# A change to a kernel

A Trainium2 kernel in raw Bass. Each change is traced through the code before it is run; then its result is given, and at the end why.

## The inputs

From the reference program:

~~~python
kernel_name = 'mk_xattn_ffn_d4_seqx_r4_65e585'
~~~

The reference program's inputs, by name, type and shape:

~~~text
x: float32 [8, 512, 256]
ctx_1024: float32 [8, 512, 256]
mask_BxSxS2_ik0: int32 [8, 512, 512]
mask_Bx1xSxS2_ik1: int32 [8, 1, 512, 512]
mask_SxS2_bk1: bool [512, 512]
L0_xattn_wq: float32 [256, 256]
L0_xattn_bq: float32 [256]
L0_xattn_wk: float32 [256, 256]
L0_xattn_bk: float32 [256]
L0_xattn_wv: float32 [256, 256]
L0_xattn_bv: float32 [256]
L0_xattn_wo: float32 [256, 256]
L0_xattn_bo: float32 [256]
L0_ffn_w1: float32 [1024, 256]
L0_ffn_conv_w: float32 [1024, 1, 3]
L0_ffn_conv_b: float32 [1024]
L0_ffn_w2: float32 [256, 1024]
L1_xattn_adj: float32 [512, 512]
L1_xattn_Wq: float32 [256, 256]
L1_xattn_bq: float32 [256]
L1_xattn_Wk: float32 [256, 256]
L1_xattn_bk: float32 [256]
L1_xattn_Wv: float32 [256, 256]
L1_xattn_bv: float32 [256]
L1_xattn_Wo: float32 [256, 256]
L1_xattn_bo: float32 [256]
L1_ffn_W_exp: float32 [256, 1024]
L1_ffn_b_exp: float32 [1024]
L1_ffn_up_weights: float32 [10, 512, 2, 2]
L1_ffn_up_bias: float32 [1024]
L1_ffn_down_weights: float32 [10, 512, 2, 2]
L1_ffn_W_con: float32 [1024, 256]
L1_ffn_b_con: float32 [256]
L1_ffn_down_bias: float32 [256]
L2_xattn_Wq: float32 [256, 256]
L2_xattn_bq: float32 [256]
L2_xattn_Wk: float32 [256, 256]
L2_xattn_bk: float32 [256]
L2_xattn_Wv: float32 [256, 256]
L2_xattn_bv: float32 [256]
L2_xattn_Er: float32 [512, 16]
L2_ffn_kernel: bfloat16 [256, 256]
L2_ffn_input_scale: float32 [1]
L2_ffn_kernel_scale: float32 [1]
L2_ffn_bias: bfloat16 [256]
L3_xattn_Wq: float32 [256, 256]
L3_xattn_bq: float32 [256]
L3_xattn_Wk: float32 [256, 256]
L3_xattn_bk: float32 [256]
L3_xattn_Wv: float32 [256, 256]
L3_xattn_bv: float32 [256]
L3_xattn_Wo: float32 [256, 256]
L3_xattn_bo: float32 [256]
L3_ffn_Ws: float32 [256, 8]
L3_ffn_bs: float32 [8]
L3_ffn_W1: float32 [8, 256, 1024]
L3_ffn_b1: float32 [8, 1024]
L3_ffn_W2: float32 [8, 1024, 256]
L3_ffn_b2: float32 [8, 256]
~~~

## The kernel

This version passes the check below. Parts that the changes do not touch are left out, as marked.

~~~python
import concourse.bass as bass
import numpy as np
from concourse import mybir
from contextlib import ExitStack
F32 = mybir.dt.float32
BF16 = mybir.dt.bfloat16
I32 = mybir.dt.int32
U8 = mybir.dt.uint8
U32 = mybir.dt.uint32
ALU = mybir.AluOpType
ACT = mybir.ActivationFunctionType
AX = mybir.AxisListType
P = 128
B, S, D = 8, 512, 256
TILES = B * S // P
TPB = S // P
DC = D // P
# ... lines 18 to 33 left out
def masked_attention(nc, x_sb, ident, ident_bf, ctxT_dram, w, layer, mask, maskT, adj=None, adjT=None):
# ... lines 35 to 48 left out
        def sb(name, shape, dt):
            return ctx.enter_context(nc.sbuf_tensor(f + name, shape, dt))
        def pb(name, shape, dt):
            return ctx.enter_context(nc.psum_tensor(f + name, shape, dt))
        def sem(name):
            return stage_semaphore(nc, sems_used, f + name)
        wq_sb, wk_sb, wv_sb, wo_sb = [sb(n, [P, DC, D], F32) for n in ("wq", "wk", "wv", "wo")]
        bq_sb, bk_sb = sb("bq", [P, DC], F32), sb("bk", [P, DC], F32)
# ... lines 57 to 63 left out
        xn = sb("xn", [P, TPB, D], F32)
# ... lines 65 to 75 left out
        stats = sb("stats", [P, TPB, 6], F32)
        moments = sb("moments", [P, TPB, 2], F32)
        rstd = sb("rstd", [P, TPB, 1], F32)
        minus_half = sb("minus_half", [P, TPB, 1], F32)
        NB = 2 if every_mask else 1
        bias = sb("bias", [P, NB, TPB, S], BD)
# ... lines 82 to 102 left out
        stats_done = sem("stats_done")
        ln_step = sem("ln_step")
        rstd_ready = sem("rstd_ready")
        xn_ready = sem("xn_ready")
# ... lines 107 to 112 left out
        apart_pe, apart_dve, apart_pool = sem("apart_pe"), sem("apart_dve"), sem("apart_pool")
        apart_act = sem("apart_act")
# ... lines 115 to 666 left out
def relative_attention(nc, x_sb, ident, ident_bf, ctxT_dram, w, layer, er):
# ... lines 668 to 681 left out
    with ctx:
        def sb(name, shape, dt):
            return ctx.enter_context(nc.sbuf_tensor(f + name, shape, dt))
        def pb(name, shape, dt):
            return ctx.enter_context(nc.psum_tensor(f + name, shape, dt))
        def sem(name):
            return stage_semaphore(nc, sems_used, f + name)
        wq_sb, wk_sb, wv_sb = [sb(n, [P, DC, D], F32) for n in ("wq", "wk", "wv")]
        bq_sb, bk_sb = sb("bq", [P, DC], F32), sb("bk", [P, DC], F32)
# ... lines 691 to 703 left out
        xn = qk32[:, :, :].rearrange("p c (t n) -> p (c t) n", n=D)
# ... lines 705 to 709 left out
        stats = sb("stats", [P, TPB, 6], F32)
        moments = sb("moments", [P, TPB, 2], F32)
        rstd = sb("rstd", [P, TPB, 1], F32)
        minus_half = sb("minus_half", [P, TPB, 1], F32)
        RING = P * GH * S
# ... lines 715 to 717 left out
        t_ps = pb("t_ps", [P, 2, TPB, P], F32)
# ... lines 719 to 726 left out
        stats_done = sem("stats_done")
        ln_step = sem("ln_step")
        rstd_ready = sem("rstd_ready")
        xn_ready = sem("xn_ready")
# ... lines 731 to 734 left out
        apart_pe, apart_dve, apart_pool = sem("apart_pe"), sem("apart_dve"), sem("apart_pool")
        apart_act = sem("apart_act")
# ... lines 737 to 911 left out
        def dve_positions(dve, b, par, positions, plan):
            for p in positions:
# ... lines 914 to 923 left out
                if has(b, s):
# ... lines 925 to 929 left out
                    for i in range(2):
                        unit = x * GH + 2 * half + i
                        dve.wait_ge(qk_done, unit + 1).then_inc(apart_dve, 1)
                        nc.vector.tensor_tensor_reduce(
                            out=scores[p % NP][:, i, 0:n], in0=qk_ps[i][:, 0:n],
                            in1=rel_in[s % NI][:, (2 * half + i) * n:(2 * half + i + 1) * n],
                            scale=-1.0, scalar=3.4028235e38, op0=ALU.add, op1=ALU.min,
# ... lines 937 to 941 left out
        def act_shared(act, n, kind, i, base, b, par):
# ... lines 943 to 952 left out
            nc.scalar.activation(qk32[:, i, :], front_ps[:, :], ACT.Identity,
                                 bias=(bq_sb if which == 0 else bk_sb)[:, i:i + 1],
                                 scale=0.25 if which == 0 else 1.0).then_inc(front_read, 1)
        def act_positions(act, b, par, positions, plan):
            for p in positions:
# ... lines 958 to 976 left out
                if has(b, u // 2):
                    _, _, n = block_of(u // 2)
                    for i in range(2):
                        act.wait_ge(scored, (b * HALVES + u) * 2 + i + 1)
                        nc.scalar.activation(scores[u % NP][:, i, 0:n], scores[u % NP][:, i, 0:n], ACT.Exp,
                                             bias=nmax[:, u % NP, i:i + 1], scale=-1.0).then_inc(exp_done, 1)
# ... lines 983 to 1046 left out
        def sp_frame(sp, b, par):
            after, then = has(b, 0) and has(b + 1, 0), has(b + 2, 0)
# ... lines 1049 to 1089 left out
        def _(pool):
            nc.gpsimd.memset(minus_half[:, :, :], -0.5).then_inc(ones_set, 1)
            nc.gpsimd.memset(v_aug[:, :, :, :, HD:HD + 1], 1.0).then_inc(ones_set, 1)
            pool_norm(pool, 0)
            pool.wait_ge(rstd_ready, 1)
# ... lines 1095 to 1098 left out
            nc.gpsimd.tensor_tensor(er_sb, er_sb, hi, ALU.subtract).then_inc(er_step, 1)
# ... lines 1100 to 1102 left out
            nc.gpsimd.tensor_tensor(lo, er_sb, mid, ALU.subtract).then_inc(er_split, 1)
# ... lines 1104 to 1131 left out
        def _(dve):
# ... lines 1133 to 1143 left out
            with dve.Fori(0, STEADY // 2) as twice:
                for k in range(2):
                    dve_positions(dve, twice * 2 + 1 + k, 1 - k, range(HALVES), PLAN)
# ... lines 1147 to 1150 left out
        def _(act):
            for n, (kind, i) in enumerate(FIRST):
                if (kind, i) == ("k", 0):
                    act.wait_ge(key_weights_in, 2 * 16)
                if (kind, i) == ("q", 0):
                    act.wait_ge(weights_in, loads())
                    nc.scalar.activation(bq_sb[:, :], bq_sb[:, :], ACT.Copy, scale=0.25).then_inc(bq_scaled, 1)
                    act.wait_ge(bq_scaled, 1)
                act_shared(act, n, kind, i, 0, -2, 0)
            act_positions(act, -1, 1, range(START, HALVES), plan_of(-1))
            act_positions(act, 0, 0, range(HALVES), plan_of(0))
            with act.Fori(0, STEADY // 2) as twice:
                for k in range(2):
                    act_positions(act, twice * 2 + 1 + k, 1 - k, range(HALVES), PLAN)
            for b in range(STEADY + 1, B):
                act_positions(act, b, b % 2, range(HALVES), plan_of(b))
            act_positions(act, B, 0, range(END), plan_of(B))
    end_stage(nc, sems_used)
MAGIC = 12582912.0
HID = 1024
HC = HID // P
def norm_buffers(sb):
# ... lines 1173 to 1178 stand in the diff
        def sb(name, shape, dt):
            return ctx.enter_context(nc.sbuf_tensor("B_" + name, shape, dt))
        def pb(name, shape, dt):
            return ctx.enter_context(nc.psum_tensor("B_" + name, shape, dt))
        def sem(name):
            return stage_semaphore(nc, sems_used, "B_" + name)
        w1_in, w2_in = sb("w1_in", [P, DC, HID], F32), sb("w2_in", [P, HC, D], F32)
        w1_q, w2_q = sb("w1_q", [P, DC, HID], BF16), sb("w2_q", [P, HC, D], BF16)
# ... lines 1187 to 1233 stand in the diff
            def inv_std(bn):
                pool.wait_ge(stats_done, bn + 1).then_inc(apart_pool, 1)
# ... lines 1236 to 1432 stand in the diff
    FAR = 3
    PAIRS = HC // 2
    COLS = D + 1
    ctx = ExitStack()
    sems_used = []
    with ctx:
        def sb(name, shape, dt):
            return ctx.enter_context(nc.sbuf_tensor("U_" + name, shape, dt))
        def pb(name, shape, dt):
            return ctx.enter_context(nc.psum_tensor("U_" + name, shape, dt))
        def sem(name):
            return stage_semaphore(nc, sems_used, "U_" + name)
        PATH = HC * 2 * ((1 << NEAR) - 1)
        up_path_sb, dn_path_sb = sb("up_path", [P, PATH], F32), sb("dn_path", [P, PATH], F32)
        up_mat, dn_mat = sb("up_mat", [P, 2, HID], F32), sb("dn_mat", [P, 2, HID], F32)
# ... lines 1448 to 1453 left out
        rows_up = sb("rows_up", [P, DC, HID], F32)
# ... lines 1455 to 1458 left out
        stats, moments, rstd, minus_half = norm_buffers(sb)
        xn, xnT = sb("xn", [P, TPB, D], F32), sb("xnT", [P, DC, S], F32)
        hid = sb("hid", [P, HC, S], F32)
        xT_ps = [pb(f"xT_ps{i}", [P, S], F32) for i in range(2)]
        h_ps = [pb(f"h_ps{i}", [P, S], F32) for i in range(2)]
        y_ps = [pb(f"y_ps{i}", [P, S], F32) for i in range(2)]
        w_ps = [pb(f"w_ps{i}", [P, S], F32) for i in range(2)]
        (up_here, exp_here, dn_here, con_here, out_here, const_set, up_step, dn_step, u_done, u_read, up_mul, up_add,
         dn_mul, dn_add, bias_set, rows_T, rows_ready, z_done, z_ready, stats_step, stats_done,
         rstd_step, rstd_ready, xn_ready, biased, xT_done, xT_ready, h_done, gelu_done, y_done, y_read, apart,
         apart_pool, ob_ready) = (
            sem(n) for n in ("up_here", "exp_here", "dn_here", "con_here", "out_here", "const_set", "up_step", "dn_step",
                             "u_done", "u_read", "up_mul", "up_add", "dn_mul", "dn_add", "bias_set", "rows_T", "rows_ready",
# ... lines 1472 to 1495 left out
        def _(pool):
            nc.gpsimd.memset(minus_half[:, :, :], -0.5).then_inc(const_set, 1)
            pool.wait_ge(const_set, 1)
            def front(bn, first):
                pool.wait_ge(stats_done, bn + 1).then_inc(apart_pool, 1)
                nc.gpsimd.tensor_scalar(rstd[:, :, :], moments[:, :, 1:2], EPS, None, ALU.add).then_inc(rstd_step, 1)
                pool.wait_ge(rstd_step, bn + 1)
                nc.gpsimd.tensor_tensor(rstd[:, :, :], rstd[:, :, :], minus_half[:, :, :], ALU.pow).then_inc(rstd_ready, 1)
# ... lines 1504 to 1509 left out
                pool.wait_ge(xn_ready, bn + 1)
# ... lines 1511 to 1516 left out
        def _(pe):
            pe.wait_ge(up_step, NEAR)
            pe.wait_ge(exp_here, 16 * 4)
            for i, ps in enumerate((*h_ps, *y_ps)):
# ... lines 1521 to 1524 left out
                last.then_inc(u_done, 1)
# ... lines 1526 to 1528 left out
            last.then_inc(u_done, 1)
            def xT(bn):
                pe.wait_ge(xn_ready, bn + 1)
# ... lines 1532 to 1559 left out
            def body(b, front, first=False):
                pe.wait_ge(xT_ready, (b + 1) * DC)
                for c in range(HC):
# ... lines 1563 to 1567 left out
                    last.then_inc(h_done, 1)
# ... lines 1569 to 1573 left out
                for t in range(TPB):
                    if not (first and t < 2):
                        pe.wait_ge(y_read, b * TPB + t - 1)
# ... lines 1577 to 1579 left out
                    last.then_inc(y_done, 1)
# ... lines 1581 to 1585 left out
        def _(dve):
# ... lines 1587 to 1616 left out
            def stats_of(bn):
                for t in range(TPB):
                    last = nc.vector.bn_stats(stats[:, t, :], x_sb[:, bass.ds(bn * TPB + t, 1), :])
                last.then_inc(stats_step, 1)
                dve.wait_ge(stats_step, bn + 1).then_inc(apart, 1)
                for t in range(TPB):
                    last = nc.vector.bn_aggr(moments[:, t, :], stats[:, t, :])
                last.then_inc(stats_done, 1)
# ... lines 1625 to 1681 left out
        def _(act):
            act.wait_ge(con_here, 16 * 2)
            for kk in range(PAIRS):
                a, _ = far_blocks(FAR - 1, kk)
                for r in range(2):
                    nc.scalar.activation(dn_prod[:, r, kk, :], dn_cols[:, 0, a, :], ACT.Copy,
                                         scale=dn_far_sb[:, FAR - 1, r, kk:kk + 1]).then_inc(dn_mul, 1)
# ... lines 1689 to 1708 left out
            def body(b):
                for c in range(HC):
                    act.wait_ge(h_done, b * HC + c + 1)
                    nc.scalar.activation(hid[:, c, :], h_ps[c % 2][:, :], ACT.Gelu, bias=hid_bias[:, c:c + 1]).then_inc(gelu_done, 1)
# ... lines 1713 to 1718 left out
def ffn_fp8(nc, x_sb, ident_bf, kern, s_in, s_k, bias):
    ctx = ExitStack()
    sems_used = []
    with ctx:
        def sb(name, shape, dt):
            return ctx.enter_context(nc.sbuf_tensor("F_" + name, shape, dt))
        def pb(name, shape, dt):
            return ctx.enter_context(nc.psum_tensor("F_" + name, shape, dt))
        def sem(name):
            return stage_semaphore(nc, sems_used, "F_" + name)
# ... lines 1729 to 1731 left out
        scales = sb("scales", [P, 2], F32)
# ... lines 1733 to 1735 left out
        stats, moments, rstd, minus_half = norm_buffers(sb)
        xb = sb("xb", [P, 2, TPB, D], BF16)
        v, m, g = (sb(n, [P, TPB * D], F32) for n in ("v", "m", "g"))
        xq = sb("xq", [P, 2, TPB, D], BF16)
        xqT = sb("xqT", [P, 2, DC, S], BF16)
        yb = sb("yb", [P, 2, D], BF16)
        yb2 = sb("yb2", [P, 2, D], BF16)
        t_ps = pb("t_ps", [P, DC, S], BF16)
        y_ps = [pb(f"y_ps{i}", [P, S], F32) for i in range(2)]
        (loaded, const_set, k_step, k_ready, stats_step, stats_done, rstd_step, rstd_ready, xb_ready, v_step, xq_ready, xqT_done,
         xqT_ready, y_done, y_read, y_bf, y_added, apart, apart_pool) = (
            sem(n) for n in ("loaded", "const_set", "k_step", "k_ready", "stats_step", "stats_done", "rstd_step", "rstd_ready",
                             "xb_ready", "v_step", "xq_ready", "xqT_done", "xqT_ready", "y_done", "y_read", "y_bf", "y_added",
                             "apart", "apart_pool"))
# ... lines 1750 to 1781 left out
            def body(b):
                pe.wait_ge(xq_ready, b + 1)
                for c in range(DC):
                    for t in range(TPB):
                        last = nc.tensor.transpose(t_ps[:, c, t * P:(t + 1) * P], xq[:, b % 2, t, c * P:(c + 1) * P], ident_bf[:, :])
                last.then_inc(xqT_done, 1)
                pe.wait_ge(xqT_ready, b + 1)
                for t in range(TPB):
                    if b * TPB + t >= 2:
                        pe.wait_ge(y_bf, b * TPB + t - 1)
                    for c in range(DC):
                        last = nc.tensor.matmul(y_ps[t % 2][:, 0:D], xqT[:, b % 2, c, t * P:(t + 1) * P], k_q[:, c, :],
                                                start=c == 0, stop=c == DC - 1)
                    last.then_inc(y_done, 1)
# ... lines 1796 to 1806 left out
            def rows(bn):
                for t in range(TPB):
                    last = nc.vector.bn_stats(stats[:, t, :], x_sb[:, bn * TPB + t, :])
                last.then_inc(stats_step, 1)
                dve.wait_ge(stats_step, bn + 1)
                for t in range(TPB):
                    last = nc.vector.bn_aggr(moments[:, t, :], stats[:, t, :])
                last.then_inc(stats_done, 1)
                dve.wait_ge(rstd_ready, bn + 1)
                for t in range(TPB):
                    last = nc.vector.tensor_scalar(xb[:, bn % 2, t, :], x_sb[:, bn * TPB + t, :],
                                                   moments[:, t, 0:1], rstd[:, t, :], ALU.subtract, ALU.mult)
                last.then_inc(xb_ready, 1)
                dve.wait_ge(xb_ready, bn + 1)
                if bn:
                    dve.wait_ge(xq_ready, bn)
                k = bn * R_STEPS
                nc.vector.tensor_scalar(v[:, :], xb[:, bn % 2, :, :].rearrange("p t n -> p (t n)"), inv[:, 0:1], None, ALU.mult).then_inc(v_step, 1)
                dve.wait_ge(v_step, k + 1)
                round_fp8(dve, v[:, :], m[:, :], g[:, :], xq[:, bn % 2, :, :].rearrange("p t n -> p (t n)"), v_step, k + 1, xq_ready)
# ... lines 1827 to 1860 left out
        def sb(name, shape, dt):
            return ctx.enter_context(nc.sbuf_tensor("M_" + name, shape, dt))
        def pb(name, shape, dt):
            return ctx.enter_context(nc.psum_tensor("M_" + name, shape, dt))
        def sem(name):
            return stage_semaphore(nc, sems_used, "M_" + name)
        TE = TILES * EX
        xn_dram = nc.dram_tensor("M_xn_dram", [B * S, D], F32)
        out_rows = out.rearrange("b s d -> (b s) d") if len(out.shape) == 3 else out
        wr = sb("wr", [P, DC, EX], F32)
        br = sb("br", [P, TPB, EX], F32)
        stats, moments, rstd, minus_half = norm_buffers(sb)
        xn, xnT = sb("xn", [P, 2, TPB, D], F32), sb("xnT", [P, DC, S], F32)
# ... lines 1874 to 1901 left out
        rows = sb("rows", [P, CT, D], F32)
# ... lines 1903 to 1905 left out
        t_ps = [pb(f"t_ps{i}", [P, S], F32) for i in range(2)]
        lg_ps = pb("lg_ps", [P, TPB, EX], F32)
        c_ps = pb("c_ps", [P, 2, EX * TILES], F32)
        h_ps = [pb(f"h_ps{i}", [P, S], F32) for i in range(2)]
        y_ps = [pb(f"y_ps{i}", [P, S], F32) for i in range(2)]
# ... lines 1911 to 1944 left out
            nc.gpsimd.iota(tile_i[:, :, :], pattern=[[0, EX], [1, TILES]], base=0, channel_multiplier=0).then_inc(g("consts"), 1)
# ... lines 1946 to 1954 left out
                nc.gpsimd.tensor_scalar(rstd[:, :, :], moments[:, :, 1:2], EPS, None, ALU.add).then_inc(g("rstd_step"), 1)
                pool.wait_ge(g("rstd_step"), b + 1)
                nc.gpsimd.tensor_tensor(rstd[:, :, :], rstd[:, :, :], minus_half[:, :, :], ALU.pow).then_inc(g("rstd_ready"), 1)
# ... lines 1958 to 2200 left out
                    nc.vector.tensor_tensor(res[:, t, :], y_ps[t % 2][:, 0:D], b2_bc[:, e, :], ALU.add).then_inc(g("y_read"), 1)
# ... lines 2202 to 2237 left out
        x_sb = ctx.enter_context(nc.sbuf_tensor("x_sb", [P, TILES, D], F32))
        ident = ctx.enter_context(nc.sbuf_tensor("ident", [P, P], F32))
# ... lines 2240 to 2266 left out
        return c(np.concatenate(found, axis=1))
# ... lines 2268 to 2272 left out
        return c(np.concatenate(found, axis=1))
# ... lines 2274 to 2319 left out
~~~

## The check

Each version is built for the chip and then run in the instruction-level simulator with its race detector on. The run must end, and the outputs must be finite and agree with the reference within bounds. A version can fail by a data race, a semaphore race, a deadlock, NaN or inf, wrong values, a read of memory that it has not written, or a refusal by the build. The simulator fills memory that was never written with NaN and refuses most reads of bytes that still belong to an earlier tile.

## Change 1, to the kernel above

~~~diff
--- before.py
+++ after.py
@@ -1173,6 +1173,8 @@
     return (sb("stats", [P, TPB, 6], F32), sb("moments", [P, TPB, 2], F32),
             sb("rstd", [P, TPB, 1], F32), sb("minus_half", [P, TPB, 1], F32))
 def ffn_bitnet(nc, x_sb, ident, ident_bf, w1T, w2T, conv_w, conv_b):
+    LAG = 3
+    RING = 4
     ctx = ExitStack()
     sems_used = []
     with ctx:
@@ -1187,47 +1189,57 @@
         abs_sum, mean_w, scale_w = (sb(n, [P, 2], F32) for n in ("abs_sum", "mean_w", "scale_w"))
         ones = sb("ones", [P, P], F32)
         taps, conv_bias = sb("taps", [P, HC, 3], F32), sb("conv_bias", [P, HC], F32)
+        tap_diag = sb("tap_diag", [P, HC, 3, P], F32)
         stats, moments, rstd, minus_half = norm_buffers(sb)
         xn = sb("xn", [P, TPB, D], F32)
         xq = sb("xq", [P, TPB, D], BF16)
         xqT = sb("xqT", [P, 2, DC, S], BF16)
-        amax, inv1, sc1 = (sb(n, [P, 2, TPB], F32) for n in ("amax", "inv1", "sc1"))
+        amax, inv1, sc1 = (sb(n, [P, TPB], F32) for n in ("amax", "inv1", "sc1"))
         diag = sb("diag", [P, TPB, P], F32)
         inv_bc = sb("inv_bc", [P, 2, S], F32)
         hs = sb("hs", [P, 2, S + 2], F32)
-        cv = sb("cv", [P, 2, S], F32)
-        act_out = sb("act_out", [P, HC, S], F32)
-        peak = sb("peak", [P, S], F32)
-        amax2, inv2, sc2 = (sb(n, [P, TPB], F32) for n in ("amax2", "inv2", "sc2"))
+        act_out = sb("act_out", [P, 2, HC, S], F32)
+        sizes, peak = sb("sizes", [P, 2, S], F32), sb("peak", [P, 2, S], F32)
+        amax2, sc2 = sb("amax2", [P, TPB], F32), sb("sc2", [P, TPB], F32)
+        inv2 = sb("inv2", [P, 2, TPB], F32)
         diag2 = sb("diag2", [P, TPB, P], F32)
-        sc_bc = sb("sc_bc", [P, S], F32)
-        hq = sb("hq", [P, HC, S], BF16)
+        sc_bc = sb("sc_bc", [P, 2, S], F32)
+        hq = sb("hq", [P, RING, S], BF16)
+        h_ps = [pb(f"h_ps{i}", [P, S], F32) for i in range(2)]
+        cv_ps = [pb(f"cv_ps{i}", [P, S], F32) for i in range(2)]
         t_ps = pb("t_ps", [P, DC, S], BF16)
-        bc_ps = pb("bc_ps", [P, S], F32)
-        h_ps = [pb(f"h_ps{i}", [P, S], F32) for i in range(2)]
-        peak_ps = pb("peak_ps", [P, TPB, P], F32)
-        y_ps = [pb(f"y_ps{i}", [P, S], F32) for i in range(2)]
-        loaded, consts, w_step, w_sum, apart, apart_pool = (sem(n) for n in ("loaded", "consts", "w_step", "w_sum", "apart", "apart_pool"))
-        stats_step, stats_done, rstd_step, rstd_ready, xn_ready, q_step = (
-            sem(n) for n in ("stats_step", "stats_done", "rstd_step", "rstd_ready", "xn_ready", "q_step"))
-        xq_ready, xqT_done, xqT_ready, bc_done, bc_ready = (
-            sem(n) for n in ("xq_ready", "xqT_done", "xqT_ready", "bc_done", "bc_ready"))
-        h_done, h_scaled, tap1, tap0, tap2, silu_done, peak_step = (
-            sem(n) for n in ("h_done", "h_scaled", "tap1", "tap0", "tap2", "silu_done", "peak_step"))
-        peak_done, sc_step, diag_ready, sc_done, sc_ready, u_done, hq_ready, y_done, y_read, w_ready = (
-            sem(n) for n in ("peak_done", "sc_step", "diag_ready", "sc_done", "sc_ready", "u_done", "hq_ready", "y_done", "y_read", "w_ready"))
+        misc_ps = pb("misc_ps", [P, TPB, P], F32)
+        y_ps = pb("y_ps", [P, TPB, D], F32)
+        w1_here, w2_here, taps_here = sem("w1_here"), sem("w2_here"), sem("taps_here")
+        consts, w_step, w_sum, w_ready = sem("consts"), sem("w_step"), sem("w_sum"), sem("w_ready")
+        taps_scaled, tap_diags = sem("taps_scaled"), sem("tap_diags")
+        apart_dve, apart_pool, apart_act, apart_pe = sem("apart_dve"), sem("apart_pool"), sem("apart_act"), sem("apart_pe")
+        stats_step, stats_done, rstd_step, rstd_ready = (sem(n) for n in ("stats_step", "stats_done", "rstd_step", "rstd_ready"))
+        xn_ready, q_step, inv1_ready, diag_ready = (sem(n) for n in ("xn_ready", "q_step", "inv1_ready", "diag_ready"))
+        xq_ready, xqT_done, xqT_ready = sem("xq_ready"), sem("xqT_done"), sem("xqT_ready")
+        inv_done, inv_ready = sem("inv_done"), sem("inv_ready")
+        h_done, h_scaled, conv_done, silu_done, folded = (sem(n) for n in ("h_done", "h_scaled", "conv_done", "silu_done", "folded"))
+        size_done = sem("size_done")
+        peak_turned, sc_step, sc2_ready, diag2_ready = (sem(n) for n in ("peak_turned", "sc_step", "sc2_ready", "diag2_ready"))
+        sc_done, sc_ready, u_done, hq_ready, y_done, y_read = (
+            sem(n) for n in ("sc_done", "sc_ready", "u_done", "hq_ready", "y_done", "y_read"))
+        def exists(b):
+            return not isinstance(b, int) or 0 <= b < B
+        def unit(b, c):
+            return b * HC + c
+        def quantised(b, par, c, lag):
+            return (b - 1, 1 - par, c - lag) if c >= lag else (b - 2, par, c - lag + HC)
         block = ctx.enter_context(nc.Block())
         @block.sync
         def _(sp):
-            sp.dma_start(w1_in[:, :, :], w1T.rearrange("(c p) n -> p c n", p=P)).then_inc(loaded, 16)
-            sp.dma_start(w2_in[:, :, :], w2T.rearrange("(c p) n -> p c n", p=P)).then_inc(loaded, 16)
-            sp.dma_start(taps[:, :, :], conv_w).then_inc(loaded, 16)
-            sp.dma_start(conv_bias[:, :], conv_b).then_inc(loaded, 16)
-        LN_STEPS, Q_STEPS = 1, 6
+            sp.dma_start(w1_in[:, :, :], w1T.rearrange("(c p) n -> p c n", p=P)).then_inc(w1_here, 16)
+            sp.dma_start(taps[:, :, :], conv_w).then_inc(taps_here, 16)
+            sp.dma_start(conv_bias[:, :], conv_b).then_inc(taps_here, 16)
+            sp.dma_start(w2_in[:, :, :], w2T.rearrange("(c p) n -> p c n", p=P)).then_inc(w2_here, 16)
         @block.gpsimd
         def _(pool):
+            nc.gpsimd.memset(minus_half[:, :, :], -0.5).then_inc(consts, 1)
             nc.gpsimd.memset(ones[:, :], 1.0).then_inc(consts, 1)
-            nc.gpsimd.memset(minus_half[:, :, :], -0.5).then_inc(consts, 1)
             nc.gpsimd.memset(hs[:, :, 0:1], 0.0).then_inc(consts, 1)
             nc.gpsimd.memset(hs[:, :, S + 1:S + 2], 0.0).then_inc(consts, 1)
             pool.wait_ge(consts, 4)
@@ -1236,197 +1248,263 @@
                 nc.gpsimd.tensor_scalar(rstd[:, :, :], moments[:, :, 1:2], EPS, None, ALU.add).then_inc(rstd_step, 1)
                 pool.wait_ge(rstd_step, bn + 1)
                 nc.gpsimd.tensor_tensor(rstd[:, :, :], rstd[:, :, :], minus_half[:, :, :], ALU.pow).then_inc(rstd_ready, 1)
-            inv_std(0)
-            def body(b, front):
-                if front:
-                    inv_std(b + 1)
-                pool.wait_ge(sc_ready, b + 1)
-                for c in range(HC):
-                    nc.gpsimd.tensor_tensor(act_out[:, c, :], act_out[:, c, :], sc_bc[:, :], ALU.mult).then_inc(u_done, 1)
-            with pool.Fori(0, B - 1) as b:
-                body(b, True)
-            body(B - 1, False)
+            with pool.Fori(0, B) as b:
+                inv_std(b)
+        def frames(engine, frame):
+            frame(-1, 1, range(HC))
+            frame(0, 0, range(HC))
+            frame(1, 1, range(HC))
+            with engine.Fori(0, (B - 4) // 2) as twice:
+                for k in range(2):
+                    frame(twice * 2 + 2 + k, k, range(HC))
+            frame(B - 2, 0, range(HC))
+            frame(B - 1, 1, range(HC))
+            frame(B, 0, range(HC))
+            frame(B + 1, 1, range(LAG + 2))
         @block.tensor
         def _(pe):
-            pe.wait_ge(w_step, 2)
-            pe.wait_ge(consts, 1)
-            nc.tensor.matmul(peak_ps[:, 0, 0:2], ones[:, :], abs_sum[:, :], start=True, stop=True).then_inc(w_sum, 1)
+            pe.wait_ge(consts, 2)
+            for k in range(2):
+                pe.wait_ge(w_step, k + 1)
+                nc.tensor.matmul(misc_ps[:, 0, k:k + 1], ones[:, :], abs_sum[:, k:k + 1], start=True, stop=True).then_inc(w_sum, 1)
+            def project(b, par, c):
+                if c == 0:
+                    pe.wait_ge(xqT_ready, b + 1)
+                if not isinstance(b, int) or unit(b, c) >= 2:
+                    pe.wait_ge(h_scaled, unit(b, c) - 1).then_inc(apart_pe, 1)
+                if isinstance(b, int) and unit(b, c) == 0:
+                    pe.wait_ge(w_ready, 1)
+                for k in range(DC):
+                    last = nc.tensor.matmul(h_ps[c % 2][:, :], w1_q[:, k, c * P:(c + 1) * P], xqT[:, par, k, :],
+                                            start=k == 0, stop=k == DC - 1)
+                last.then_inc(h_done, 1)
+            def convolve(b, c):
+                if isinstance(b, int) and unit(b, c) == 0:
+                    pe.wait_ge(tap_diags, 1)
+                pe.wait_ge(h_scaled, unit(b, c) + 1).then_inc(apart_pe, 1)
+                if not isinstance(b, int) or unit(b, c) >= 2:
+                    pe.wait_ge(silu_done, unit(b, c) - 1)
+                for k in range(3):
+                    last = nc.tensor.matmul(cv_ps[c % 2][:, :], tap_diag[:, c, k, :], hs[:, c % 2, k:k + S],
+                                            start=k == 0, stop=k == 2)
+                last.then_inc(conv_done, 1)
             def rows_in(bn):
                 pe.wait_ge(xq_ready, bn + 1)
                 for c in range(DC):
                     for t in range(TPB):
                         last = nc.tensor.transpose(t_ps[:, c, t * P:(t + 1) * P], xq[:, t, c * P:(c + 1) * P], ident_bf[:, :])
                 last.then_inc(xqT_done, 1)
-                for t in range(TPB):
-                    last = nc.tensor.matmul(bc_ps[:, t * P:(t + 1) * P], ones[:, :], diag[:, t, :], start=True, stop=True)
-                last.then_inc(bc_done, 1)
-            rows_in(0)
-            pe.wait_ge(w_ready, 1)
-            def body(b, front):
-                par = b % 2
-                pe.wait_ge(bc_ready, b + 1)
-                pe.wait_ge(xqT_ready, b + 1)
-                for c in range(HC):
-                    if c >= 2:
-                        pe.wait_ge(h_scaled, b * HC + c - 1)
-                    for k in range(DC):
-                        last = nc.tensor.matmul(h_ps[c % 2][:, :], w1_q[:, k, c * P:(c + 1) * P],
-                                                xqT[:, bass.ds(par, 1), k, :], start=k == 0, stop=k == DC - 1)
-                    last.then_inc(h_done, 1)
-                if front:
-                    rows_in(b + 1)
-                pe.wait_ge(peak_step, (b + 1) * HC * 2)
-                for t in range(TPB):
-                    last = nc.tensor.transpose(peak_ps[:, t, :], peak[:, t * P:(t + 1) * P], ident[:, :])
-                last.then_inc(peak_done, 1)
-                pe.wait_ge(diag_ready, b + 1)
-                for t in range(TPB):
-                    last = nc.tensor.matmul(peak_ps[:, t, :], ones[:, :], diag2[:, t, :], start=True, stop=True)
-                last.then_inc(sc_done, 1)
-                pe.wait_ge(hq_ready, (b + 1) * HC)
-                for t in range(TPB):
-                    if t >= 2:
-                        pe.wait_ge(y_read, b * TPB + t - 1)
-                    for c in range(HC):
-                        last = nc.tensor.matmul(y_ps[t % 2][:, 0:D], hq[:, c, t * P:(t + 1) * P], w2_q[:, c, :],
-                                                start=c == 0, stop=c == HC - 1)
-                    last.then_inc(y_done, 1)
-            with pe.Fori(0, B - 1) as b:
-                body(b, True)
-            body(B - 1, False)
+                pe.wait_ge(diag_ready, bn + 1)
+                if not isinstance(bn, int) or bn >= 2:
+                    pe.wait_ge(sc_ready, bn - 1)
+                nc.tensor.matmul(misc_ps[:, :, :], ones[:, :], diag[:, :, :], start=True, stop=True).then_inc(inv_done, 1)
+            def peaks(bn, par):
+                pe.wait_ge(folded, (bn + 1) * HC)
+                if not isinstance(bn, int) or bn < B - 1:
+                    pe.wait_ge(inv_ready, bn + 2)
+                for t in range(TPB):
+                    last = nc.tensor.transpose(misc_ps[:, t, :], peak[:, par, t * P:(t + 1) * P], ident[:, :])
+                last.then_inc(peak_turned, 1)
+            def scales(bn):
+                pe.wait_ge(diag2_ready, bn + 1)
+                nc.tensor.matmul(misc_ps[:, :, :], ones[:, :], diag2[:, :, :], start=True, stop=True).then_inc(sc_done, 1)
+            def contract(b, c):
+                if c == 0 and (not isinstance(b, int) or b >= 1):
+                    pe.wait_ge(y_read, b * TPB)
+                pe.wait_ge(hq_ready, unit(b, c) + 1).then_inc(apart_pe, 1)
+                for t in range(TPB):
+                    last = nc.tensor.matmul(y_ps[:, t, :], hq[:, c % RING, t * P:(t + 1) * P], w2_q[:, c, :],
+                                            start=c == 0, stop=c == HC - 1)
+                last.then_inc(y_done, 1)
+            def frame(b, par, slots):
+                for c in slots:
+                    after = (b, par, c + 1) if c < HC - 1 else (b + 1, 1 - par, 0)
+                    if exists(after[0]) and c < HC - 1:
+                        project(*after)
+                    if exists(b):
+                        convolve(b, c)
+                    if c == 1 and exists(b - 1):
+                        peaks(b - 1, 1 - par)
+                    if c == 2 and exists(b - 1):
+                        scales(b - 1)
+                    if c == 6 and exists(b + 1):
+                        rows_in(b + 1)
+                    if c == HC - 1 and exists(after[0]):
+                        project(*after)
+                    bq, _, cq = quantised(b, par, c, LAG + 1)
+                    if exists(bq):
+                        contract(bq, cq)
+            frames(pe, frame)
         @block.vector
         def _(dve):
-            dve.wait_ge(loaded, 64)
+            def stats_of(bn):
+                for t in range(TPB):
+                    last = nc.vector.bn_stats(stats[:, t, :], x_sb[:, bass.ds(bn * TPB + t, 1), :])
+                last.then_inc(stats_step, 1)
+                dve.wait_ge(stats_step, bn + 1).then_inc(apart_dve, 1)
+                for t in range(TPB):
+                    last = nc.vector.bn_aggr(moments[:, t, :], stats[:, t, :])
+                last.then_inc(stats_done, 1)
+            def normalise(bn):
+                dve.wait_ge(rstd_ready, bn + 1)
+                for t in range(TPB):
+                    last = nc.vector.tensor_scalar(xn[:, t, :], x_sb[:, bass.ds(bn * TPB + t, 1), :],
+                                                   moments[:, t, 0:1], rstd[:, t, :], ALU.subtract, ALU.mult)
+                last.then_inc(xn_ready, 1)
+            def row_scales(bn):
+                dve.wait_ge(xn_ready, bn + 1)
+                k = bn * 3
+                nc.vector.tensor_reduce(amax[:, :], xn[:, :, :], axis=AX.X, op=ALU.max, apply_absolute_value=True).then_inc(q_step, 1)
+                dve.wait_ge(q_step, k + 1)
+                nc.vector.tensor_scalar(inv1[:, :], amax[:, :], 1e-5, 1.0 / 127.0, ALU.max, ALU.mult).then_inc(q_step, 1)
+                dve.wait_ge(q_step, k + 2)
+                nc.vector.reciprocal(sc1[:, :], inv1[:, :]).then_inc(inv1_ready, 1)
+            def quantise_rows(bn):
+                dve.wait_ge(inv1_ready, bn + 1)
+                for t in range(TPB):
+                    last = nc.vector.tensor_scalar(xn[:, t, :], xn[:, t, :], sc1[:, t:t + 1], MAGIC, ALU.mult, ALU.add)
+                last.then_inc(q_step, 1)
+                dve.wait_ge(q_step, bn * 3 + 3)
+                nc.vector.tensor_scalar(xq[:, :, :], xn[:, :, :], -MAGIC, None, ALU.add).then_inc(xq_ready, 1)
+            def scale(b, par, c):
+                if c == 0:
+                    dve.wait_ge(inv_ready, b + 1)
+                dve.wait_ge(h_done, unit(b, c) + 1).then_inc(apart_dve, 1)
+                if not isinstance(b, int) or unit(b, c) >= 2:
+                    dve.wait_ge(conv_done, unit(b, c) - 1)
+                nc.vector.tensor_tensor(hs[:, c % 2, 1:S + 1], h_ps[c % 2][:, :], inv_bc[:, par, :], ALU.mult).then_inc(h_scaled, 1)
+            def fold(b, par, c):
+                dve.wait_ge(size_done, unit(b, c) + 1).then_inc(apart_dve, 1)
+                if c:
+                    dve.wait_ge(folded, unit(b, c))
+                nc.vector.tensor_tensor(peak[:, par, :], sizes[:, c % 2, :],
+                                        peak[:, par, :] if c else sizes[:, 0, :], ALU.max).then_inc(folded, 1)
+            def batch_scales(bn, par):
+                dve.wait_ge(peak_turned, bn + 1)
+                k = bn * 2
+                nc.vector.tensor_reduce(amax2[:, :], misc_ps[:, :, :], axis=AX.X, op=ALU.max, apply_absolute_value=True).then_inc(sc_step, 1)
+                dve.wait_ge(sc_step, k + 1)
+                nc.vector.tensor_scalar(amax2[:, :], amax2[:, :], 1e-5, 1.0 / 127.0, ALU.max, ALU.mult).then_inc(sc_step, 1)
+                dve.wait_ge(sc_step, k + 2)
+                nc.vector.reciprocal(sc2[:, :], amax2[:, :]).then_inc(sc2_ready, 1)
+                nc.vector.tensor_scalar(inv2[:, par, :], amax2[:, :], mean_w[:, 1:2], None, ALU.mult).then_inc(sc2_ready, 1)
+            def quantise(b, par, c):
+                if c == 0:
+                    dve.wait_ge(sc_ready, b + 1)
+                nc.vector.tensor_tensor(act_out[:, par, c, :], act_out[:, par, c, :], sc_bc[:, par, :], ALU.mult).then_inc(u_done, 1)
+            def round_unit(b, par, c):
+                dve.wait_ge(u_done, unit(b, c) + 1).then_inc(apart_dve, 1)
+                if not isinstance(b, int) or unit(b, c) >= RING:
+                    dve.wait_ge(y_done, unit(b, c) - RING + 1)
+                nc.vector.tensor_scalar(hq[:, c % RING, :], act_out[:, par, c, :], MAGIC, -MAGIC, ALU.add, ALU.add).then_inc(hq_ready, 1)
+            def out_rows(b, par):
+                dve.wait_ge(y_done, (b + 1) * HC)
+                dve.wait_ge(sc2_ready, (b + 1) * 2)
+                for t in range(TPB):
+                    tile = x_sb[:, bass.ds(b * TPB + t, 1), :]
+                    nc.vector.scalar_tensor_tensor(tile, y_ps[:, t, :].rearrange("p (a n) -> p a n", a=1), inv2[:, par, t:t + 1],
+                                                   tile, op0=ALU.mult, op1=ALU.add).then_inc(y_read, 1)
+            stats_of(0)
+            normalise(0)
+            row_scales(0)
+            quantise_rows(0)
+            dve.wait_ge(w1_here, 16)
             nc.vector.tensor_reduce(abs_sum[:, 0:1], w1_in[:, :, :], axis=AX.XY, op=ALU.add, apply_absolute_value=True).then_inc(w_step, 1)
+            dve.wait_ge(w2_here, 16)
             nc.vector.tensor_reduce(abs_sum[:, 1:2], w2_in[:, :, :], axis=AX.XY, op=ALU.add, apply_absolute_value=True).then_inc(w_step, 1)
-            dve.wait_ge(w_sum, 1)
-            nc.vector.tensor_scalar(mean_w[:, :], peak_ps[:, 0, 0:2], 1.0 / (D * HID), 1e-5, ALU.mult, ALU.max).then_inc(w_step, 1)
+            dve.wait_ge(w_sum, 2)
+            nc.vector.tensor_scalar(mean_w[:, :], misc_ps[:, 0, 0:2], 1.0 / (D * HID), 1e-5, ALU.mult, ALU.max).then_inc(w_step, 1)
             dve.wait_ge(w_step, 3)
+            dve.wait_ge(taps_here, 32)
+            nc.vector.tensor_scalar(taps[:, :, :], taps[:, :, :], mean_w[:, 0:1], None, ALU.mult).then_inc(taps_scaled, 1)
             nc.vector.reciprocal(scale_w[:, :], mean_w[:, :]).then_inc(w_step, 1)
             dve.wait_ge(w_step, 4)
             nc.vector.tensor_scalar(w1_in[:, :, :], w1_in[:, :, :], scale_w[:, 0:1], 1.0, ALU.mult, ALU.min).then_inc(w_step, 1)
-            nc.vector.tensor_scalar(w2_in[:, :, :], w2_in[:, :, :], scale_w[:, 1:2], 1.0, ALU.mult, ALU.min).then_inc(w_step, 1)
-            nc.vector.tensor_scalar(taps[:, :, :], taps[:, :, :], mean_w[:, 0:1], None, ALU.mult).then_inc(w_step, 1)
-            dve.wait_ge(w_step, 7)
+            dve.wait_ge(w_step, 5)
             nc.vector.tensor_scalar(w1_in[:, :, :], w1_in[:, :, :], -1.0, MAGIC, ALU.max, ALU.add).then_inc(w_step, 1)
-            nc.vector.tensor_scalar(w2_in[:, :, :], w2_in[:, :, :], -1.0, MAGIC, ALU.max, ALU.add).then_inc(w_step, 1)
-            dve.wait_ge(w_step, 9)
-            nc.vector.tensor_scalar(w1_q[:, :, :], w1_in[:, :, :], -MAGIC, None, ALU.add).then_inc(w_step, 1)
-            nc.vector.tensor_scalar(w2_q[:, :, :], w2_in[:, :, :], -MAGIC, None, ALU.add).then_inc(w_step, 1)
-            dve.wait_ge(w_step, 11)
-            nc.vector.tensor_copy(scale_w[:, :], mean_w[:, :]).then_inc(w_ready, 1)
-            def rows(bn):
-                for t in range(TPB):
-                    last = nc.vector.bn_stats(stats[:, t, :], x_sb[:, bass.ds(bn * TPB + t, 1), :])
-                last.then_inc(stats_step, 1)
-                dve.wait_ge(stats_step, bn + 1).then_inc(apart, 1)
-                for t in range(TPB):
-                    last = nc.vector.bn_aggr(moments[:, t, :], stats[:, t, :])
-                last.then_inc(stats_done, 1)
-                dve.wait_ge(rstd_ready, bn + 1)
-                for t in range(TPB):
-                    last = nc.vector.tensor_scalar(xn[:, t, :], x_sb[:, bass.ds(bn * TPB + t, 1), :],
-                                                   moments[:, t, 0:1], rstd[:, t, :], ALU.subtract, ALU.mult)
-                last.then_inc(xn_ready, 1)
-                dve.wait_ge(xn_ready, bn + 1)
-                k = bn * 5
-                nc.vector.tensor_reduce(amax[:, 0, :], xn[:, :, :], axis=AX.X, op=ALU.max, apply_absolute_value=True).then_inc(q_step, 1)
-                dve.wait_ge(q_step, k + 1)
-                nc.vector.tensor_scalar(inv1[:, 0, :], amax[:, 0, :], 1e-5, 1.0 / 127.0, ALU.max, ALU.mult).then_inc(q_step, 1)
-                dve.wait_ge(q_step, k + 2)
-                nc.vector.reciprocal(sc1[:, 0, :], inv1[:, 0, :]).then_inc(q_step, 1)
-                dve.wait_ge(q_step, k + 3)
-                for t in range(TPB):
-                    nc.vector.tensor_scalar(diag[:, t, :], ident[:, :], inv1[:, 0, t:t + 1], None, ALU.mult)
-                    last = nc.vector.tensor_scalar(xn[:, t, :], xn[:, t, :], sc1[:, 0, t:t + 1], MAGIC, ALU.mult, ALU.add)
-                last.then_inc(q_step, 1)
-                dve.wait_ge(q_step, k + 4)
-                nc.vector.tensor_scalar(xq[:, :, :], xn[:, :, :], -MAGIC, None, ALU.add).then_inc(q_step, 1)
-                dve.wait_ge(q_step, k + 5)
-                nc.vector.tensor_copy(amax[:, 1, :], inv1[:, 0, :]).then_inc(xq_ready, 1)
-            def rows_out(bn):
-                dve.wait_ge(xqT_done, bn + 1)
-                nc.vector.tensor_copy(xqT[:, bass.ds(bn % 2, 1), :, :], t_ps[:, :, :].rearrange("p (a c) t -> p a c t", a=1)).then_inc(xqT_ready, 1)
-                dve.wait_ge(bc_done, bn + 1)
-                nc.vector.tensor_copy(inv_bc[:, bass.ds(bn % 2, 1), :], bc_ps[:, :].rearrange("p (a t) -> p a t", a=1)).then_inc(bc_ready, 1)
-            rows(0)
-            rows_out(0)
-            def body(b, front):
-                par = b % 2
-                n = b * HC
-                for c in range(HC + 2):
-                    if c < HC:
-                        dve.wait_ge(h_done, n + c + 1)
-                        if c >= 2:
-                            dve.wait_ge(tap2, n + c - 1)
-                        nc.vector.tensor_tensor(hs[:, c % 2, 1:S + 1].rearrange("p (a t) -> p a t", a=1),
-                                                h_ps[c % 2][:, :].rearrange("p (a t) -> p a t", a=1),
-                                                inv_bc[:, bass.ds(par, 1), :], ALU.mult).then_inc(h_scaled, 1)
-                    if c == 1 and front:
-                        rows(b + 1)
-                    k = c - 1
-                    if 0 <= k < HC:
-                        dve.wait_ge(tap1, n + k + 1)
-                        nc.vector.scalar_tensor_tensor(cv[:, k % 2, :], hs[:, k % 2, 0:S], taps[:, k, 0:1], cv[:, k % 2, :],
-                                                       op0=ALU.mult, op1=ALU.add).then_inc(tap0, 1)
-                        dve.wait_ge(tap0, n + k + 1)
-                        nc.vector.scalar_tensor_tensor(cv[:, k % 2, :], hs[:, k % 2, 2:S + 2], taps[:, k, 2:3], cv[:, k % 2, :],
-                                                       op0=ALU.mult, op1=ALU.add).then_inc(tap2, 1)
-                    k = c - 2
-                    if k >= 0:
-                        dve.wait_ge(silu_done, n + k + 1)
-                        if k:
-                            dve.wait_ge(peak_step, n * 2 + 2 * k)
-                        nc.vector.scalar_tensor_tensor(peak[:, :], act_out[:, k, :], -1.0, peak[:, :] if k else act_out[:, 0, :],
-                                                       op0=ALU.mult, op1=ALU.max).then_inc(peak_step, 1)
-                        dve.wait_ge(peak_step, n * 2 + 2 * k + 1)
-                        nc.vector.tensor_tensor(peak[:, :], peak[:, :], act_out[:, k, :], ALU.max).then_inc(peak_step, 1)
-                if front:
-                    rows_out(b + 1)
-                dve.wait_ge(peak_done, b + 1)
-                k = b * 4
-                nc.vector.tensor_reduce(amax2[:, :], peak_ps[:, :, :], axis=AX.X, op=ALU.max, apply_absolute_value=True).then_inc(sc_step, 1)
-                dve.wait_ge(sc_step, k + 1)
-                nc.vector.tensor_scalar(amax2[:, :], amax2[:, :], 1e-5, 1.0 / 127.0, ALU.max, ALU.mult).then_inc(sc_step, 1)
-                dve.wait_ge(sc_step, k + 2)
-                nc.vector.reciprocal(sc2[:, :], amax2[:, :]).then_inc(sc_step, 1)
-                nc.vector.tensor_scalar(inv2[:, :], amax2[:, :], mean_w[:, 1:2], None, ALU.mult).then_inc(sc_step, 1)
-                dve.wait_ge(sc_step, k + 4)
-                for t in range(TPB):
-                    last = nc.vector.tensor_scalar(diag2[:, t, :], ident[:, :], sc2[:, t:t + 1], None, ALU.mult)
-                last.then_inc(diag_ready, 1)
-                dve.wait_ge(sc_done, b + 1)
-                nc.vector.tensor_copy(sc_bc[:, :], peak_ps[:, :, :].rearrange("p t n -> p (t n)")).then_inc(sc_ready, 1)
-                for c in range(HC):
-                    dve.wait_ge(u_done, n + c + 1)
-                    nc.vector.tensor_scalar(hq[:, c, :], act_out[:, c, :], MAGIC, -MAGIC, ALU.add, ALU.add).then_inc(hq_ready, 1)
-                for t in range(TPB):
-                    dve.wait_ge(y_done, b * TPB + t + 1)
-                    tile = x_sb[:, bass.ds(b * TPB + t, 1), :]
-                    nc.vector.scalar_tensor_tensor(tile, y_ps[t % 2][:, 0:D].rearrange("p (a n) -> p a n", a=1), inv2[:, t:t + 1],
-                                                   tile, op0=ALU.mult, op1=ALU.add).then_inc(y_read, 1)
-            with dve.Fori(0, B - 1) as b:
-                body(b, True)
-            body(B - 1, False)
+            dve.wait_ge(w_step, 6)
+            nc.vector.tensor_scalar(w1_q[:, :, :], w1_in[:, :, :], -MAGIC, None, ALU.add).then_inc(w_ready, 1)
+            def second_weights():
+                nc.vector.tensor_scalar(w2_in[:, :, :], w2_in[:, :, :], scale_w[:, 1:2], 1.0, ALU.mult, ALU.min).then_inc(w_step, 1)
+                dve.wait_ge(w_step, 7)
+                nc.vector.tensor_scalar(w2_in[:, :, :], w2_in[:, :, :], -1.0, MAGIC, ALU.max, ALU.add).then_inc(w_step, 1)
+                dve.wait_ge(w_step, 8)
+                nc.vector.tensor_scalar(w2_q[:, :, :], w2_in[:, :, :], -MAGIC, None, ALU.add).then_inc(w_ready, 1)
+            def frame(b, par, slots):
+                for c in slots:
+                    after = (b, par, c + 1) if c < HC - 1 else (b + 1, 1 - par, 0)
+                    bq, pq, cq = quantised(b, par, c, LAG)
+                    if exists(bq):
+                        quantise(bq, pq, cq)
+                    if exists(after[0]) and (c == HC - 1 or exists(b)):
+                        scale(*after)
+                    if exists(bq):
+                        round_unit(bq, pq, cq)
+                    before = (b, par, c - 1) if c else (b - 1, 1 - par, HC - 1)
+                    if exists(before[0]):
+                        fold(*before)
+                    if isinstance(b, int) and b == 0 and c == 0:
+                        second_weights()
+                    if c == 1 and exists(b - 1):
+                        batch_scales(b - 1, 1 - par)
+                    if c == LAG + 1 and exists(b - 2):
+                        out_rows(b - 2, par)
+                    if exists(b + 1) and exists(b):
+                        if c == 0:
+                            stats_of(b + 1)
+                        if c == 2:
+                            normalise(b + 1)
+                        if c == 3:
+                            row_scales(b + 1)
+                        if c == 5:
+                            quantise_rows(b + 1)
+            frames(dve, frame)
         @block.scalar
         def _(act):
-            act.wait_ge(w_ready, 1)
-            act.wait_ge(consts, 4)
-            def body(b):
-                n = b * HC
-                for c in range(HC + 1):
-                    if c < HC:
-                        act.wait_ge(h_scaled, n + c + 1)
-                        if c >= 2:
-                            act.wait_ge(silu_done, n + c - 1)
-                        nc.scalar.activation(cv[:, c % 2, :], hs[:, c % 2, 1:S + 1], ACT.Identity, bias=conv_bias[:, c:c + 1],
-                                             scale=taps[:, c, 1:2]).then_inc(tap1, 1)
-                    k = c - 1
-                    if k >= 0:
-                        act.wait_ge(tap2, n + k + 1)
-                        nc.scalar.activation(act_out[:, k, :], cv[:, k % 2, :], ACT.Silu).then_inc(silu_done, 1)
-            with act.Fori(0, B) as b:
-                body(b)
+            def silu(b, par, c):
+                act.wait_ge(conv_done, unit(b, c) + 1).then_inc(apart_act, 1)
+                nc.scalar.activation(act_out[:, par, c, :], cv_ps[c % 2][:, :], ACT.Silu, bias=conv_bias[:, c:c + 1]).then_inc(silu_done, 1)
+                act.wait_ge(silu_done, unit(b, c) + 1).then_inc(apart_act, 1)
+                if not isinstance(b, int) or unit(b, c) >= 2:
+                    act.wait_ge(folded, unit(b, c) - 1)
+                nc.scalar.activation(sizes[:, c % 2, :], act_out[:, par, c, :], ACT.Abs).then_inc(size_done, 1)
+            def row_diag(bn):
+                act.wait_ge(inv1_ready, bn + 1).then_inc(apart_act, 1)
+                for t in range(TPB):
+                    last = nc.scalar.activation(diag[:, t, :], ident[:, :], ACT.Copy, scale=inv1[:, t:t + 1])
+                last.then_inc(diag_ready, 1)
+            def rows_out(bn, par):
+                act.wait_ge(xqT_done, bn + 1).then_inc(apart_act, 1)
+                nc.scalar.activation(xqT[:, par, :, :], t_ps[:, :, :], ACT.Copy).then_inc(xqT_ready, 1)
+                act.wait_ge(inv_done, bn + 1).then_inc(apart_act, 1)
+                nc.scalar.activation(inv_bc[:, par, :], misc_ps[:, :, :].rearrange("p t n -> p (t n)"), ACT.Copy).then_inc(inv_ready, 1)
+            def batch_diag(bn):
+                act.wait_ge(sc2_ready, 2 * bn + 2).then_inc(apart_act, 1)
+                for t in range(TPB):
+                    last = nc.scalar.activation(diag2[:, t, :], ident[:, :], ACT.Copy, scale=sc2[:, t:t + 1])
+                last.then_inc(diag2_ready, 1)
+            def batch_scale(bn, par):
+                act.wait_ge(sc_done, bn + 1).then_inc(apart_act, 1)
+                nc.scalar.activation(sc_bc[:, par, :], misc_ps[:, :, :].rearrange("p t n -> p (t n)"), ACT.Copy).then_inc(sc_ready, 1)
+            row_diag(0)
+            act.wait_ge(taps_scaled, 1)
+            for c in range(HC):
+                for k in range(3):
+                    last = nc.scalar.activation(tap_diag[:, c, k, :], ident[:, :], ACT.Copy, scale=taps[:, c, k:k + 1])
+            last.then_inc(tap_diags, 1)
+            def frame(b, par, slots):
+                for c in slots:
+                    if exists(b):
+                        silu(b, par, c)
+                    if c == 1 and exists(b - 1):
+                        batch_diag(b - 1)
+                    if c == 2 and exists(b - 1):
+                        batch_scale(b - 1, 1 - par)
+                    if c == 4 and exists(b + 1) and exists(b):
+                        row_diag(b + 1)
+                    if c == 6 and exists(b + 1):
+                        rows_out(b + 1, 1 - par)
+            frames(act, frame)
     end_stage(nc, sems_used)
 def ffn_butterfly(nc, x_sb, ident, w_expT, b_exp, up_path, up_far, up_bias, w_con, dn_path, dn_far, out_bias):
     NEAR = 7
~~~

### Trace

1. The diff in order.
 - `LAG = 3`, `RING = 4` are added.
 - Buffers: `tap_diag` is new; `act_out`, `peak`, `sc_bc`, `inv2` gain a parity; `hq` becomes a ring of 4; `cv` becomes `cv_ps`.
 - PSUM: `bc_ps` and `peak_ps` become one `misc_ps`; `y_ps` becomes one `[P, TPB, D]` tensor.
 - Semaphores: split loads, split `w_ready`, new `inv_*`, `folded`, `size_done`, `sc2_ready`, `diag2_ready`.
 - SP: loads in a new order. Pool: only `inv_std(b)` remains in the loop.
 - PE, DVE, ACT: rewritten as `frame(b, par, slots)`, run from b = -1 to B + 1.

2. PSUM space. `h_ps` takes 2 banks, `cv_ps` 2, `t_ps` 2·512·2 = 2048 bytes, 1, `misc_ps` 4·128·4 = 2048 bytes, 1, and `y_ps` 4·256·4 = 4096 bytes, 2. The sum is 8, which is all of PSUM. Each matmul output is at most 512 fp32 columns, and each `y_ps[:, t, :]` of 1 KiB stays inside one bank.

3. SBUF. The largest additions are `act_out` from 16 to 32 KiB and `tap_diag` at 8·3·128·4 = 12 KiB. With `x_sb` (32 KiB) and weights (24 KiB), the printed buffers stay far below 208 KiB.

4. Can the frames deadlock? In frame b at c = 1, `peaks(b - 1)` waits `folded` ≥ 8b. DVE folds unit (b-1, 7) in frame b at c = 0, and its `size_done` comes from ACT in frame b-1. It also waits `inv_ready` ≥ b+1, given by `rows_out(b)` in frame b-1 at c = 6. Then `rows_in(b + 1)` waits `sc_ready` ≥ b, given by `batch_scale(b - 1)` in frame b at c = 2. `contract` of unit (b-1, 0) at c = 4 waits `y_read` ≥ 4(b-1); DVE runs `out_rows(b - 2)` at c = 4, after `y_done` ≥ 8(b-1), whose last unit PE contracts at c = 3. No cycle appears.

5. The ring. `round_unit` of unit n waits `y_done` ≥ n-3, so the contraction of unit n-4 is finished before slot n % 4 is rewritten. For n = 4 the wait is `y_done` ≥ 1. The slot is free.

6. `hs` and `cv_ps`. `scale` of unit n waits `conv_done` ≥ n-1, so unit n-2 has been convolved; `convolve` waits `silu_done` ≥ n-1, so bank n % 2 has been read. The edge columns of `hs` are set before `pool.wait_ge(consts, 4)`, and `rstd_ready` carries that order to DVE and from there to PE. Both ends close.

7. Who uses `misc_ps`, and is each handover ordered? In a middle frame b the sequence is:
 - `peaks(b - 1)` writes after `inv_ready`, so ACT has read the inverse scales;
 - DVE's `amax2` reduce reads after `peak_turned`;
 - `scales(b - 1)` writes after `diag2_ready`, which follows `sc2_ready`, which follows the reduce;
 - ACT reads after `sc_done`;
 - `rows_in(b + 1)` writes after `sc_ready`.
 These steady handovers close.

8. The first use of `misc_ps` is at start-up. PE runs `nc.tensor.matmul(misc_ps[:, 0, k:k + 1], ...)` for k = 0, 1, each `.then_inc(w_sum, 1)`. DVE runs `dve.wait_ge(w_sum, 2)` and then reads `misc_ps[:, 0, 0:2]` into `mean_w`, raising `w_step` to 3. The question is what holds PE's next write to `misc_ps` until that read is over.

9. PE enters `frame(-1, 1, range(HC))`. For c = 0 to 5 no `project` runs, since `after[0]` is -1, `convolve` and `peaks` do not exist, and `quantised` gives negative batches. At c = 6 `exists(0)` holds, so `rows_in(0)` runs. Its waits are:
 - `pe.wait_ge(xq_ready, 1)`: raised in `quantise_rows(0)`, which DVE issues before the weight reduces;
 - `pe.wait_ge(diag_ready, 1)`: raised by ACT's `row_diag(0)`, which needs only `inv1_ready` ≥ 1, also before the weight reduces;
 - `if not isinstance(bn, int) or bn >= 2`: false for bn = 0, so `sc_ready` is not waited on.
 Then `nc.tensor.matmul(misc_ps[:, :, :], ones[:, :], diag[:, :, :], ...)` writes all 512 columns, including columns 0 and 1.

10. Could another wait close it? `pe.wait_ge(w_ready, 1)` sits in `project` for unit 0, which runs at c = 7, after `rows_in(0)`. `w_step` is waited on by PE only to 2. ACT's `taps_scaled` wait would follow the `mean_w` read, but it comes after `row_diag(0)` and raises `tap_diags`, which PE first waits on in frame 0. No path leads from the DVE read to this PE write. The removed code kept `bc_ps` apart from `peak_ps`, so that separation is gone. Between the second `w_sum` and the write stand only eight transposes, which is timing and not order. The Trainium skill's PSUM page says a TensorE write and a VectorE read on one bank and quadrant are a collision that software must guard by semaphore. This is an unordered pair on the same bytes as well as the same bank.

11. `y_ps`. `contract(b, c)` loops t inside and c outside with `start=c == 0`. Tiles t = 0 and 1 share a bank, as do 2 and 3. At c = 0 the start of t = 1 clears the written bits of the whole bank, t = 0's included. At c = 1 the matmul for t = 0 finds its bits clear and overwrites, losing the c = 0 part; t = 2 loses its own likewise. The PSUM page states this rule for two open groups in one bank. That gives finite wrong sums in half the rows, starting only in frame 1, at c = 4 and 5.

12. `w2_q` is written on DVE in frame 0 and read by PE after `hq_ready` from frame 1, a later DVE instruction; batch 0's rounding lies well beyond it. `inv2[:, par]` is rewritten two frames later, after `out_rows` has read it. `amax2` and `sc2` are reused only after `sc_ready` of the earlier batch. Neither adds a fault.

13. Weighing. Two faults stand: the unordered `misc_ps` write of `rows_in(0)` against the `mean_w` read, and the cleared written bits in `y_ps`. The first is met at start-up and is unordered in the semaphore graph whatever the timing, so the race detector should stop there; the wrong sums would be seen only in a finished output. The forecast is a data race, with wrong values as the alternative if the detector lets the pair through.

Verdict before the run: it fails with a data race (chance of passing: 4 in 100).

### Result

The version failed with a data race.

~~~text
PsumBankConflict: PSUM bank conflict (core 0): DVE READ(B_misc_ps) and the earlier PE WRITE(B_misc_ps) both use PSUM bank 5, partitions 0-31, and nothing orders them: the earlier instruction is PE instruction #2635 and engine DVE is only synchronized with PE instructions through #2626.
Prior Instruction I-16287 :  PE Matmult wait:S[B_diag_ready]>=1 out=[dt.float32@B_misc_ps_set:[[512, 128], [1, 512]]] in=[dt.float32@B_diag_set:[[512, 128], [1, 512]], dt.float32@B_ones_set:[[128, 128], [1, 128]]] start_tensor_calc=True stop_tensor_calc=True tile_size=(128, 128) tile_position=(0, 0)  update:S[B_inv_done]++1
Current Instruction I-17636 : DVE TensorScalarPtr wait:S[B_w_sum]>=2 out=[dt.float32@B_mean_w_set:[[2, 128], [1, 2]]] in=[dt.float32@B_misc_ps_set:[[512, 128], [1, 2]], 0.000003814697265625, 0.00001] op0=AluOpType.mult reverse0=False op1=AluOpType.max reverse1=False apply_transpose=False is_tensor_scalar_addr=False is_scalar_tensor_tensor=False is_tensor_tensor_scan=False negate_second_output=False  update:S[B_w_step]++1
~~~

## Trying a fix

Steps 8 to 10 found this. PE #2635 is the `inv_done` matmul of `rows_in(0)`; #2626 is the second `w_sum` matmul, with the eight transposes between. `w_step` reaching 3 marks DVE's `mean_w` read, so PE must await it. Step 11's `y_ps` start flags are mended too.

~~~diff
--- before.py
+++ after.py
@@ -1296,4 +1296,6 @@
                 last.then_inc(xqT_done, 1)
                 pe.wait_ge(diag_ready, bn + 1)
+                if isinstance(bn, int) and bn == 0:
+                    pe.wait_ge(w_step, 3)
                 if not isinstance(bn, int) or bn >= 2:
                     pe.wait_ge(sc_ready, bn - 1)
@@ -1315,5 +1317,5 @@
                 for t in range(TPB):
                     last = nc.tensor.matmul(y_ps[:, t, :], hq[:, c % RING, t * P:(t + 1) * P], w2_q[:, c, :],
-                                            start=c == 0, stop=c == HC - 1)
+                                            start=c == 0 and t % 2 == 0, stop=c == HC - 1)
                 last.then_inc(y_done, 1)
             def frame(b, par, slots):
~~~

The third `w_step` increment belongs to the `mean_w` read, which needs only the loads and `w_sum`, so the new wait adds no cycle. In `y_ps`, tiles 0 and 2 clear their banks once; tiles 1 and 3 then overwrite on clear bits, and later c add. `y_read` guards both banks beforehand. The remaining risk is a fault in later frames that the early stop hid; the other handovers, recounted, close. Chance of passing: 82 in 100.

The patched version stopped with an error in the simulator.

~~~text
RuntimeError: I-16664: start=False matmul into B_y_ps outside an open accumulation group in that PSUM bank (none started, already stopped, or the data belongs to another group): missing start=True?
~~~

### A second try, on top of the first

The run is past the `misc_ps` race, so that cure holds, but the `y_ps` mend fell short. With `start=c == 0 and t % 2 == 0`, tile 1's first matmul is `start=False` on columns that tile 0's group never opened, and the simulator refuses a group without its own start. Restoring `start=c == 0` alone would bring back step 11's cleared bits. The c-outer order keeps four groups open at once, so each needs a bank of its own: y_ps of 4·512·4 = 8192 bytes, four banks. With `t_ps` and `misc_ps` that leaves two, one for `h_ps` and one for `cv_ps`. `project` of unit n must then wait `h_scaled` ≥ n, and `convolve` `silu_done` ≥ n. The ring and the frames stay.

~~~diff
--- before.py
+++ after.py
@@ -1206,9 +1206,9 @@
         sc_bc = sb("sc_bc", [P, 2, S], F32)
         hq = sb("hq", [P, RING, S], BF16)
-        h_ps = [pb(f"h_ps{i}", [P, S], F32) for i in range(2)]
-        cv_ps = [pb(f"cv_ps{i}", [P, S], F32) for i in range(2)]
+        h_ps = [pb("h_ps", [P, S], F32)] * 2
+        cv_ps = [pb("cv_ps", [P, S], F32)] * 2
         t_ps = pb("t_ps", [P, DC, S], BF16)
         misc_ps = pb("misc_ps", [P, TPB, P], F32)
-        y_ps = pb("y_ps", [P, TPB, D], F32)
+        y_ps = pb("y_ps", [P, TPB, S], F32)
         w1_here, w2_here, taps_here = sem("w1_here"), sem("w2_here"), sem("taps_here")
         consts, w_step, w_sum, w_ready = sem("consts"), sem("w_step"), sem("w_sum"), sem("w_ready")
@@ -1271,6 +1271,6 @@
                 if c == 0:
                     pe.wait_ge(xqT_ready, b + 1)
-                if not isinstance(b, int) or unit(b, c) >= 2:
-                    pe.wait_ge(h_scaled, unit(b, c) - 1).then_inc(apart_pe, 1)
+                if not isinstance(b, int) or unit(b, c) >= 1:
+                    pe.wait_ge(h_scaled, unit(b, c)).then_inc(apart_pe, 1)
                 if isinstance(b, int) and unit(b, c) == 0:
                     pe.wait_ge(w_ready, 1)
@@ -1283,6 +1283,6 @@
                     pe.wait_ge(tap_diags, 1)
                 pe.wait_ge(h_scaled, unit(b, c) + 1).then_inc(apart_pe, 1)
-                if not isinstance(b, int) or unit(b, c) >= 2:
-                    pe.wait_ge(silu_done, unit(b, c) - 1)
+                if not isinstance(b, int) or unit(b, c) >= 1:
+                    pe.wait_ge(silu_done, unit(b, c))
                 for k in range(3):
                     last = nc.tensor.matmul(cv_ps[c % 2][:, :], tap_diag[:, c, k, :], hs[:, c % 2, k:k + S],
@@ -1316,6 +1316,6 @@
                 pe.wait_ge(hq_ready, unit(b, c) + 1).then_inc(apart_pe, 1)
                 for t in range(TPB):
-                    last = nc.tensor.matmul(y_ps[:, t, :], hq[:, c % RING, t * P:(t + 1) * P], w2_q[:, c, :],
-                                            start=c == 0 and t % 2 == 0, stop=c == HC - 1)
+                    last = nc.tensor.matmul(y_ps[:, t, 0:D], hq[:, c % RING, t * P:(t + 1) * P], w2_q[:, c, :],
+                                            start=c == 0, stop=c == HC - 1)
                 last.then_inc(y_done, 1)
             def frame(b, par, slots):
@@ -1405,5 +1405,5 @@
                 for t in range(TPB):
                     tile = x_sb[:, bass.ds(b * TPB + t, 1), :]
-                    nc.vector.scalar_tensor_tensor(tile, y_ps[:, t, :].rearrange("p (a n) -> p a n", a=1), inv2[:, par, t:t + 1],
+                    nc.vector.scalar_tensor_tensor(tile, y_ps[:, t, 0:D].rearrange("p (a n) -> p a n", a=1), inv2[:, par, t:t + 1],
                                                    tile, op0=ALU.mult, op1=ALU.add).then_inc(y_read, 1)
             stats_of(0)
~~~

Each output tile now opens and closes its group alone in its bank, and PSUM totals 1+1+1+1+4 = 8. The tighter waits ask only for earlier work: `scale` of unit n-1 needs the convolution of n-3, and `silu` of n-1 precedes that slot's extra work, so no cycle appears. A fault in later frames, where the run has not yet been, remains the chief risk. Chance of passing: 84 in 100.

The patched version passed the check.

The run confirms both mends together, in the simulator and not on a chip; none was tested alone. The patch cures the faults but gives up the double buffering of `h_ps` and `cv_ps`. "each needs a bank of its own" is false by the PSUM page: one start, on the first matmul in the bank, can serve two tiles on disjoint columns. "columns that tile 0's group never opened" and "the simulator refuses a group without its own start" are unproven: `stop=c == HC - 1` on tile 0 also comes before tile 1's last matmul, and the message names a stopped group among its possible grounds. Setting `stop` on odd tiles only, with the first try's `start`, might be another mend.

## Why change 1 failed

The deciding rule is the PSUM page's: engines sharing a bank and quadrant must be separated by a semaphore. Before the change the inverse scales had `bc_ps` and the weight sums had `peak_ps`, so the first broadcast could not reach the sums.

The second fault was in the `start` and `stop` flags. By the same page, a start clears the written bits of the whole bank in the quadrants it writes. Interleaved tiles that share a bank and quadrant may therefore have only one start, on the first matmul there; the simulator's message also names a group already stopped as a ground for refusal. Before the change t was the outer loop, so each tile finished its sum before the next tile in that bank began.

On a chip the race could spoil the results, depending on timing: by the PSUM page an overlap of the two is a collision with mostly wrong reads, and a write landing first replaces the weight sums.

The trace in hindsight. The forecast was right, and steps 8 to 10 decided it. The second fault, in step 11, is real by the PSUM page's rule; its wrong sums alone were not run. Step 13 took wrong values for the alternative, but the first try's run shows that the simulator also checks accumulation groups, so it might have refused the original order with an error instead. The first try mended `start` but left `stop` on both tiles of a bank; the simulator refused it, and the message does not tell which of its grounds applied. The patched version gives each tile a bank and starts every tile at c = 0. Its pass supports, for the simulator, steps 4, 5 and 7 on deadlock, the ring and the steady `misc_ps` handovers; the PSUM layout of step 2 and the `cv_ps` wait of step 6 were passed only in altered form.

To carry over. When buffers with separate PSUM banks are merged into one, list every reader, the start-up ones included, and check that the next matmul into that bank waits on a semaphore raised by that read or by work ordered after it; guards that skip the wait for the first trips need their own check. Where tiles share a bank and quadrant and the accumulation loop is outermost, check that no `start` there follows the first matmul's, and for the simulator that no `stop` precedes the last matmul, or give each tile its own bank.
